# A change to a kernel

A Trainium2 kernel in raw Bass. Each change is traced through the code before it is run; then its result is given, and at the end why.

## The kernel

This version passes the check below. Parts that the changes do not touch are left out, as marked.

~~~python
from contextlib import ExitStack
import numpy as np
import concourse.bass as bass
from concourse import mybir
F32 = mybir.dt.float32
F32R = mybir.dt.float32r
BF16 = mybir.dt.bfloat16
ALU = mybir.AluOpType
ACT = mybir.ActivationFunctionType
AX_X = mybir.AxisListType.X
P = 128
EPS = 1e-5
MASKED = 1e30
LN_FLOOR = 60
BANK = 512
def need(engine, semaphore, count):
    if not isinstance(count, int) or count > 0:
        engine.wait_ge(semaphore, count)
def macaron_kernel(nc, x_in, w_qkv, w_proj, q_w, k_w, y_w, gate_w, gate_b, w_up_a, w_up_b, w_down, out):
    T, C = x_in.shape
    H = w_qkv.shape[0]
    D = P
    E = gate_w.shape[1]
    J = w_down.shape[0]
    INTER = J // (E + 1)
    TB = T // P
    CC = C // P
    JT = -(-J // P)
    JPAD = JT * P
    JTAIL = J - (JT - 1) * P
    HB = TB // 2
    HT = T // 2
    assert (T, C, D) == (1024, 256, 128) and HT == BANK
    SLOPE = [2.0 ** (-8.0 / H * (h + 1)) for h in range(2)]
    SLOPE_STEP = 2.0 ** (-8.0 / H * 2)
    QSCALE = -float(D) ** -0.5
    CHUNKS = [[(c, min(4, t + 1 - c)) for c in range(0, t + 1, 4)] for t in range(TB)]
    FIRST = [sum(len(CHUNKS[u]) for u in range(t)) for t in range(TB)]
    NCH = sum(len(c) for c in CHUNKS)
    with ExitStack() as ctx:
        def sb(name, shape, dt=F32):
            return ctx.enter_context(nc.sbuf_tensor(name, shape, dt))
        def sem(name):
            return ctx.enter_context(nc.semaphore(name))
# ... lines 45 to 48 left out
        ROW_AT = [18, 12, 15, 8, 0, 15, 8, 0]
        srow = sb("srow", [P, 21 * P])
        stage_a = srow[:, HB * C:].bitcast(BF16)[:, 0:CC * J].rearrange("p (c j) -> p c j", c=CC)
        PAIR_AT = [8, 0, 8, 0]
# ... lines 53 to 74 left out
        yT_lo = sb("yT_lo", [P, T], F32R)
# ... lines 76 to 79 left out
        expert_of = sb("expert_of", [P, JPAD], F32R)
        xn = [t[:, 0:HB * C].rearrange("p (b c) -> p b c", c=C) for t in (ysq, srow)]
        cwT = qT_hi[:, 0, :]
        gt, eq = (ysq[:, k * TB * E * E:(k + 1) * TB * E * E].rearrange("p (b f) -> p b f", f=E) for k in range(2))
        flat = qkv[:, :, :].rearrange("p b d -> p (b d)")
        LAG = 4
        SRING = LAG + 1
# ... lines 87 to 89 left out
        HRING = 3
# ... lines 91 to 94 left out
        bn = sb("bn", [P, TB, 6])
        mv = sb("mv", [P, TB, 2])
        lnv = sb("lnv", [P, TB])
        rstd = sb("rstd", [P, TB])
        qk_ss = sb("qk_ss", [P, 2, HB * 2])
        qk_ln = sb("qk_ln", [P, 2, HB * 2])
# ... lines 101 to 109 left out
        q_scale = sb("q_scale", [P, 1])
        k_scale = sb("k_scale", [P, 1])
        y_scale = sb("y_scale", [P, 1])
        epst = sb("epst", [P, 1])
        slope_step = sb("slope_step", [P, 1])
        carrier = sb("carrier", [P, 1])
        gw = sb("gw", [P, CC, E])
        gw2 = sb("gw2", [P, CC, 2 * E], F32R)
        gb = sb("gb", [P, TB * E])
        lower = sb("lower", [P, E, E])
        R = {n: sb("r_" + n, [P, TB * E]) for n in
             ("z", "a", "u", "w", "lw", "d", "i", "rd", "v", "sp", "L", "mn", "s", "b")}
        R |= {"rank": R["d"], "cw": R["w"]}
        ps = ctx.enter_context(nc.psum_tensor("ps", [P, 8, BANK], F32))
        PT_BANK, M_BANK = 2, 4
        Y_BANK = (7, 6)
        X_BANK = (6, 7)
        A_BANKS, B_BANKS, G_BANK, ACC_BANK = (0, 1, 6), (2, 3, 7), 4, 6
        scores = ps[:, 0:2, :].rearrange("p a t -> p (a t)")
        y_sums = ps[:, X_BANK[0], 0:TB]
        s_x = [sem(f"s_x{i}") for i in range(2)]
        s_small = sem("s_small")
        s_in_a, s_in_b, s_in_d = sem("s_in_a"), sem("s_in_b"), sem("s_in_d")
        s_w = [sem(f"s_w{i}") for i in range(2)]
        s_wp = [sem(f"s_wp{i}") for i in range(2)]
        s_expert = sem("s_expert")
        s_out = sem("s_out")
        s_zeroed, s_const = sem("s_zeroed"), sem("s_const")
        s_cwzero, s_cwone = sem("s_cwzero"), sem("s_cwone")
        s_escratch, s_eof, s_dist, s_cast_d = sem("s_escratch"), sem("s_eof"), sem("s_dist"), sem("s_cast_d")
        s_alibi = sem("s_alibi")
        s_sq, s_qkn = sem("s_sq"), sem("s_qkn")
        s_xn_pool = sem("s_xn_pool")
        s_wlo, s_wplo, s_vlo = sem("s_wlo"), sem("s_wplo"), sem("s_vlo")
        s_cast_a = sem("s_cast_a")
        s_lnv, s_rstd, s_xThi = sem("s_lnv"), sem("s_rstd"), sem("s_xThi")
        s_rt_act, s_cwhi = sem("s_rt_act"), sem("s_cwhi")
        s_silu, s_hhi = sem("s_silu"), sem("s_hhi")
        s_exp, s_pthi, s_row = sem("s_exp"), sem("s_pthi"), sem("s_row")
        s_qkln, s_qkr, s_xhi, s_vhi = sem("s_qkln"), sem("s_qkr"), sem("s_xhi"), sem("s_vhi")
        s_yhi, s_ysq, s_yln, s_yf = sem("s_yhi"), sem("s_ysq"), sem("s_yln"), sem("s_yf")
        s_whi, s_wphi = sem("s_whi"), sem("s_wphi")
        s_cast_b, s_gw, s_qs = sem("s_cast_b"), sem("s_gw"), sem("s_qs")
        s_bn, s_mv, s_xn, s_xTlo = sem("s_bn"), sem("s_mv"), sem("s_xn"), sem("s_xTlo")
        s_rt_dve, s_cwT = sem("s_rt_dve"), sem("s_cwT")
        s_m, s_h, s_hlo, s_acc = sem("s_m"), sem("s_h"), sem("s_hlo"), sem("s_acc")
        s_ttr, s_ptlo, s_qkss, s_xlo = sem("s_ttr"), sem("s_ptlo"), sem("s_qkss"), sem("s_xlo")
        s_ylo, s_ye, s_yt, s_pjadd = sem("s_ylo"), sem("s_ye"), sem("s_yt"), sem("s_pjadd")
        s_xtr, s_logit, s_cwtr = sem("s_xtr"), sem("s_logit"), sem("s_cwtr")
        s_a, s_b, s_g, s_down = sem("s_a"), sem("s_b"), sem("s_g"), sem("s_down")
        s_scored, s_pt, s_pv, s_qkv = sem("s_scored"), sem("s_pt"), sem("s_pv"), sem("s_qkv")
        s_xt, s_pj, s_yss = sem("s_xt"), sem("s_pj"), sem("s_yss")
        RT_DVE, RT_ACT = 22, 5
        block = ctx.enter_context(nc.Block())
        KB, QB, KA, QA = range(4)
        def xuse(i, pos):
            return 2 + 4 * i + pos
        def pair_part(pT, t, b0, nb):
            at = PAIR_AT[t // 2] + b0
            return pT[:, at:at + nb, (t % 2) * P:(t % 2 + 1) * P]
        def chunk_bank(t, c, nb):
            return ps[:, PT_BANK + (FIRST[t] + c) % 2, 0:nb * P].rearrange("p (b k) -> p b k", k=P)
        def ab_slot(u):
            return u if u < 3 else (u + 1) % 2
        def ab_before(u):
            return u - 3 if u < 5 else u - 2
        def half_columns(half):
            return slice(half * HT, (half + 1) * HT)
        def run_heads(engine, body):
            for i in (-1, 0, 1):
                body(i, i // 2, i % 2)
            with engine.Fori(1, H // 2 - 1) as it:
                body(2 * it, it, 0)
                body(2 * it + 1, it, 1)
            for i in (H - 2, H - 1, H):
                body(i, i // 2, i % 2)
        def qk_steps(attention):
            return (HB, HB + 1) if attention else (HB - 1, HB)
        def parts(i):
            if not isinstance(i, int):
                return True, True, True, True
            return 0 <= i < H, i + 1 < H, i >= 1, i + 2 < H
        @block.sync
        def _(sp):
            def load_down():
                sp.dma_start(stage_d[:, 0:JT - 1, :],
                             w_down[0:(JT - 1) * P, :].rearrange("(t p) c -> p t c", p=P)).then_inc(s_in_d, 16)
            def load_down_tail():
                sp.dma_start(stage_d[0:JTAIL, JT - 1, :], w_down[(JT - 1) * P:, :]).then_inc(s_in_d, 16)
            sp.dma_start(x[:, 0:HB, :], x_in[0:HT, :].rearrange("(b p) c -> p b c", p=P)).then_inc(s_x[0], 16)
            sp.dma_start(x[:, HB:, :], x_in[HT:, :].rearrange("(b p) c -> p b c", p=P)).then_inc(s_x[1], 16)
            for dst, src in ((gw[:, :, :], gate_w.rearrange("(c p) e -> p c e", p=P)), (gb[:, :], gate_b),
                             (q_w_sb[:, :], q_w), (k_scale[:, :], k_w), (y_scale[:, :], y_w)):
                sp.dma_start(dst, src).then_inc(s_small, 16)
            sp.dma_start(stage_b, w_up_b.rearrange("(c p) j -> p c j", p=P)).then_inc(s_in_b, 16)
            load_down()
            sp.wait_ge(s_zeroed, 3)
            load_down_tail()
            sp.dma_start(stage_a, w_up_a.rearrange("(c p) j -> p c j", p=P)).then_inc(s_in_a, 16)
            sp.wait_ge(s_eof, 2)
            sp.dma_start(expert_of[32:32 + E + 1, :].bitcast(F32), expert_of[0:E + 1, :].bitcast(F32)).then_inc(s_expert, 16)
            def load_w(n, slot):
                need(sp, s_wlo, n - 1)
                sp.dma_start(wraw[:, slot, :, :], w_qkv[n, :, :, :]).then_inc(s_w[slot], 16)
            def load_wp(n, slot):
                need(sp, s_wplo, n - 1)
                sp.dma_start(wpraw[:, slot, :], w_proj[n, :, :]).then_inc(s_wp[slot], 16)
            sp.wait_ge(s_cast_d, 1)
            for n in range(2):
                load_w(n, n)
                load_wp(n, n)
            for n in (2, 3):
                load_w(n, n % 2)
            with sp.Fori(2, H // 2) as it:
                for slot in range(2):
                    load_w(2 * it + slot, slot)
                    load_wp(2 * it + slot - 2, slot)
            for n in (H - 2, H - 1):
                load_wp(n, n % 2)
            sp.wait_ge(s_zeroed, 4)
            load_down()
            load_down_tail()
            for half in range(2):
                sp.wait_ge(s_acc, 2 * 3 + 2 * half)
                sp.dma_start(out[half * HT:(half + 1) * HT, :].rearrange("(b p) c -> p b c", p=P),
                             x[:, half * HB:(half + 1) * HB, :]).then_inc(s_out, 16)
            sp.wait_ge(s_out, 32)
        @block.gpsimd
        def _(pool):
# ... lines 239 to 252 left out
            def clear_combine_rows(f):
                need(pool, s_qkss, 2 * H * f)
                pool.memset(cw_rows[:, :, :], 0.0).then_inc(s_cwzero, 1)
                pool.wait_ge(s_cwzero, f + 1)
                for r in (0, 32):
                    last = pool.memset(cw_rows[:, :, r + E:r + E + 1], 1.0)
                last.then_inc(s_cwone, 1)
# ... lines 260 to 264 left out
                pool.wait_ge(s_escratch, 2 * n + 1)
                pool.affine_select(out=expert_f[:, 0:k], in_=expert_f[:, 0:k], compare_op=ALU.is_ge, fill=0.0,
                                   base=lo, pattern=[[1, k]], channel_multiplier=-INTER).then_inc(s_escratch, 1)
                pool.wait_ge(s_escratch, 2 * n + 2)
                pool.affine_select(out=expert_of[:, lo:lo + k], in_=expert_f[:, 0:k], compare_op=ALU.is_ge, fill=0.0,
                                   base=INTER - 1 - lo, pattern=[[-1, k]], channel_multiplier=INTER).then_inc(s_eof, 1)
            pool.wait_ge(s_in_d, 32)
            pool.tensor_copy(down[:, :, :], stage_d[:, :, :]).then_inc(s_cast_d, 1)
            pool.wait_ge(s_cast_b, 1)
            dist = alibi[:, 1, :]
            pool.iota(dist, pattern=[[-1, T]], base=T - P, channel_multiplier=1,
                      allow_small_or_imprecise_dtypes=True).then_inc(s_dist, 1)
            pool.wait_ge(s_dist, 1)
            pool.affine_select(out=dist, in_=dist, compare_op=ALU.is_ge, fill=MASKED, base=T - P,
                               pattern=[[-1, T]], channel_multiplier=1).then_inc(s_dist, 1)
            pool.wait_ge(s_dist, 2)
            pool.tensor_scalar(alibi[:, 0, :], dist, SLOPE[0], None, ALU.mult).then_inc(s_alibi, 1)
            pool.tensor_scalar(dist, dist, SLOPE[1], None, ALU.mult).then_inc(s_alibi, 1)
            def split_w(n, slot):
                pool.wait_ge(s_whi, n + 1)
                pool.tensor_tensor(w_lo[:, :, :], wraw[:, slot, :, :], w_hi[:, :, :].bitcast(F32), ALU.subtract)\
                    .then_inc(s_wlo, 1)
            def square_qk(n, half):
                pool.wait_ge(s_row, TB * n + HB * (half + 1))
                need(pool, s_qkss, 2 * n + half)
                qk = qkv[:, half * HB:(half + 1) * HB, 0:2 * D]
                pool.tensor_tensor(sq[:, :, :], qk, qk, ALU.mult).then_inc(s_sq, 1)
            def scale_qk(n, half):
                pool.wait_ge(s_qkr, 2 * n + half + 1)
                qk = qkv[:, half * HB:(half + 1) * HB, 0:2 * D].rearrange("p b (a d) -> p b a d", a=2)
                r = qk_r[:, half, :].rearrange("p (b a) -> p b a", a=2).unsqueeze(3).to_broadcast([P, HB, 2, D])
                pool.tensor_tensor(qk, qk, r, ALU.mult).then_inc(s_qkn, 1)
            def normalise(m):
                pool.wait_ge(s_rstd, m + 1)
                for b in range(HB):
                    tb = m % 2 * HB + b
                    last = pool.tensor_scalar(xn[m % 2][:, b, :], x[:, tb, :], mv[:, tb, 0:1], rstd[:, tb:tb + 1],
                                              ALU.subtract, ALU.mult)
                last.then_inc(s_xn_pool, 1)
            split_w(0, 0)
            normalise(2)
            step_t = slope_step[:, :]
            def body(i, it, par):
                att, nxt, prev, after = parts(i)
                n = i + 1
                if prev and nxt:
                    pool.wait_ge(s_ttr, TB * i)
                    pool.tensor_tensor(alibi[:, 1 - par, :], alibi[:, 1 - par, :], step_t.to_broadcast([P, T]), ALU.mult)\
                        .then_inc(s_alibi, 1)
                if nxt:
                    square_qk(n, 0)
                if prev:
                    pool.wait_ge(s_wphi, i)
                    pool.tensor_tensor(wp_lo[:, :], wpraw[:, 1 - par, :], wp_hi[:, :].bitcast(F32), ALU.subtract)\
                        .then_inc(s_wplo, 1)
                if nxt:
                    scale_qk(n, 0)
                    square_qk(n, 1)
                    pool.wait_ge(s_vhi, n + 1)
                    pool.tensor_tensor(v_lo[:, 1 - par, :, :], qkv[:, :, 2 * D:3 * D],
                                       v_hi[:, 1 - par, :, :].bitcast(F32), ALU.subtract).then_inc(s_vlo, 1)
                if after:
                    split_w(i + 2, par)
                if nxt:
                    scale_qk(n, 1)
            run_heads(pool, body)
            normalise(4)
            pool.wait_ge(s_wlo, H)
            pool.wait_ge(s_wplo, H)
            pool.memset(stage_d[:, JT - 1, :], 0.0).then_inc(s_zeroed, 1)
            clear_combine_rows(1)
            pool.wait_ge(s_scored, TB * H)
            pool.wait_ge(s_in_d, 64)
            pool.tensor_copy(down[:, :, :], stage_d[:, :, :]).then_inc(s_cast_d, 1)
        @block.scalar
        def _(act):
            def norm_factors(m):
                half = slice(m % 2 * HB, (m % 2 + 1) * HB)
                act.wait_ge(s_mv, m + 1)
                act.activation(lnv[:, half], mv[:, half, 1], ACT.Ln, bias=epst[:, :]).then_inc(s_lnv, 1)
                act.wait_ge(s_lnv, m + 1)
                act.activation(rstd[:, half], lnv[:, half], ACT.Exp, scale=-0.5).then_inc(s_rstd, 1)
            def stream_hi(m):
                for c in range(CC):
                    act.wait_ge(s_xtr, CC * m + c + 1)
                    act.activation(xT_hi[:, c, half_columns(m % 2)], ps[:, 2 * (m % 2) + c, :], ACT.Copy)\
                        .then_inc(s_xThi, 1)
            def ffn(f):
                base = RT_DVE * f
                for n, (name, src, func, scale, after_dve) in enumerate((
                        ("a", "z", ACT.Abs, 1.0, 2), ("u", "a", ACT.Exp, -1.0, 2), ("lw", "w", ACT.Ln, 1.0, 3),
                        ("L", "sp", ACT.Ln, 1.0, 12), ("s", "L", ACT.Exp, 0.5, 14))):
                    act.wait_ge(s_rt_dve, base + after_dve)
                    if n == 1:
                        act.wait_ge(s_rt_act, RT_ACT * f + 1)
                    act.activation(R[name][:, :], R[src][:, :], func, scale=scale).then_inc(s_rt_act, 1)
                act.preload_act_table_set("silu_and_others")
                def hi(d):
                    g = 2 * JT * f + d
                    act.wait_ge(s_h, g + 1)
                    need(act, s_down, g - HRING + 1)
                    act.activation(hT_hi[:, g % HRING, :], ff_h[:, g % 2, :], ACT.Copy).then_inc(s_hhi, 1)
# ... lines 367 to 389 left out
            def split_w(n, slot, use):
                act.wait_ge(s_w[slot], 16 * (use + 1))
                need(act, s_qkv, TB * n)
                act.activation(w_hi[:, :, :], wraw[:, slot, :, :], ACT.Copy).then_inc(s_whi, 1)
# ... lines 394 to 400 left out
            def exp(i, par, t):
                act.wait_ge(s_ttr, TB * i + t + 1)
                row = srow[:, P * ROW_AT[t]:P * (ROW_AT[t] + t + 1)]
                act.activation(row, row, ACT.Exp, bias=neg_max[:, par, t:t + 1], scale=-1.0,
                               accum_out=row_sum[:, par, t:t + 1]).then_inc(s_exp, 1)
            def qkv_row(n, tb):
                act.wait_ge(s_qkv, TB * n + tb + 1)
                if tb == 0:
                    need(act, s_vlo, n)
                act.activation(qkv[:, tb, :], ps[:, M_BANK + tb % 2, 0:3 * D], ACT.Copy).then_inc(s_row, 1)
            def pt_hi(i, t):
                for c, (b0, nb) in enumerate(CHUNKS[t]):
                    ch = NCH * i + FIRST[t] + c
                    act.wait_ge(s_pt, ch + 1)
                    act.activation(pair_part(pT_hi, t, b0, nb), chunk_bank(t, c, nb), ACT.Copy).then_inc(s_pthi, 1)
            def x_hi(use, half, dst, scale):
                act.wait_ge(s_xt, use + 1)
                act.activation(dst, ps[:, X_BANK[half], :], ACT.Copy, scale=scale[:, :]).then_inc(s_xhi, 1)
            def half_of(tile, par, half):
                return tile[:, par, half * HT:(half + 1) * HT]
            def qk_rsqrt(n, half):
                act.wait_ge(s_qkss, 2 * n + half + 1)
                act.activation(qk_ln[:, half, :], qk_ss[:, half, :], ACT.Ln, scale=1.0 / D, bias=epst[:, :])\
                    .then_inc(s_qkln, 1)
                act.wait_ge(s_qkln, 2 * n + half + 1)
                act.activation(qk_r[:, half, :], qk_ln[:, half, :], ACT.Exp, scale=-0.5).then_inc(s_qkr, 1)
            def y_hi(h, half):
                act.wait_ge(s_pv, 2 * h + half + 1)
                need(act, s_pj, 4 * (h - 1) + 2 * half + 2)
                act.activation(yT_hi[:, half_columns(half)], ps[:, Y_BANK[half], :], ACT.Copy, scale=y_scale[:, :])\
                    .then_inc(s_yhi, 1)
                need(act, s_yss, h)
                act.activation(ysq[:, half_columns(half)], ps[:, Y_BANK[half], :], ACT.Square).then_inc(s_ysq, 1)
            def y_rsqrt(h):
                act.wait_ge(s_yt, h + 1)
                act.activation(y_ln[:, :], y_t[:, :], ACT.Ln).then_inc(s_yln, 1)
                act.wait_ge(s_yln, h + 1)
                act.activation(y_f[:, :], y_ln[:, :], ACT.Exp, scale=-0.5).then_inc(s_yf, 1)
            act.wait_ge(s_qs, 1)
            def body(i, it, par):
                att, nxt, prev, after = parts(i)
                n = i + 1
                for t in range(TB):
                    if not (att or prev) and t == 1:
                        norm_factors(3)
                    if not (att or prev) and t == 2:
                        stream_hi(3)
                        qk_rsqrt(n, 0)
                    if att:
                        pt_hi(i, t)
                    if nxt and t < HB:
                        qkv_row(n, 2 * t)
                    if att and t < 2:
                        dst, pos, scale = ((kT_hi, KB, k_scale), (qT_hi, QB, q_scale))[t]
                        x_hi(xuse(i, pos), 1, half_of(dst, par, 1), scale)
                    if nxt and t in qk_steps(att):
                        dst, pos, scale = ((kT_hi, KA, k_scale), (qT_hi, QA, q_scale))[qk_steps(att).index(t)]
                        x_hi(xuse(i, pos), 0, half_of(dst, 1 - par, 0), scale)
                    if nxt and t == 4:
                        act.wait_ge(s_row, TB * (n + 1))
                        act.activation(v_hi[:, 1 - par, :, :], qkv[:, :, 2 * D:3 * D], ACT.Copy).then_inc(s_vhi, 1)
                    if after and t == 5:
                        split_w(i + 2, par, it + 1)
                    if att and t < TB - 3:
                        exp(i, par, t + 2)
                    if att and t == TB - 2:
                        exp(i, par, t + 1)
                    if nxt and t < HB:
                        qkv_row(n, 2 * t + 1)
                    if nxt and t == 7:
                        qk_rsqrt(n, 1)
                    if att and t == 7:
                        y_hi(i, 0)
                    if nxt and t >= TB - 2:
                        exp(n, 1 - par, t - (TB - 2))
                    if prev and t == 1:
                        wp_use = it - 1 + (par + 1) // 2
                        act.wait_ge(s_wp[1 - par], 16 * (wp_use + 1))
                        need(act, s_pj, 4 * (i - 1))
                        act.activation(wp_hi[:, :], wpraw[:, 1 - par, :], ACT.Copy).then_inc(s_wphi, 1)
                    if nxt and att and t == 2:
                        qk_rsqrt(n, 0)
                    if prev and t == 2:
                        y_hi(i - 1, 1)
                    if prev and t == 3:
                        y_rsqrt(i - 1)
            run_heads(act, body)
# ... lines 488 to 493 left out
        def _(dve):
            def prepare_small():
                dve.wait_ge(s_small, 80)
                dve.tensor_copy(gw2[:, :, 0:E], gw[:, :, :]).then_inc(s_gw, 1)
                dve.tensor_scalar(q_scale[:, :], q_w_sb[:, :], QSCALE, None, ALU.mult).then_inc(s_qs, 1)
                dve.wait_ge(s_gw, 1)
                dve.tensor_tensor(gw2[:, :, E:2 * E], gw[:, :, :], gw2[:, :, 0:E].bitcast(F32), ALU.subtract)\
                    .then_inc(s_gw, 1)
            def norm_stats(m):
                blocks = range(m % 2 * HB, (m % 2 + 1) * HB)
                if m < 2:
                    dve.wait_ge(s_x[m], 16)
                for tb in blocks:
                    last = dve.bn_stats(bn[:, tb, :], x[:, tb, :])
                last.then_inc(s_bn, 1)
                dve.wait_ge(s_bn, m + 1)
                for tb in blocks:
                    last = dve.bn_aggr(mv[:, tb, :], bn[:, tb, :])
                last.then_inc(s_mv, 1)
            def normalise(m):
                dve.wait_ge(s_rstd, m + 1)
                for b in range(HB):
                    tb = m % 2 * HB + b
                    last = dve.tensor_scalar(xn[m % 2][:, b, :], x[:, tb, :], mv[:, tb, 0:1], rstd[:, tb:tb + 1],
                                             ALU.subtract, ALU.mult)
                last.then_inc(s_xn, 1)
            def stream_lo(m):
                for c in range(CC):
                    dve.wait_ge(s_xThi, CC * m + c + 1)
                    dst = (slice(None), c, half_columns(m % 2))
                    dve.tensor_tensor(xT_lo[dst], ps[:, 2 * (m % 2) + c, :], xT_hi[dst].bitcast(F32), ALU.subtract)\
                        .then_inc(s_xTlo, 1)
            def ffn(f):
                def gate(u):
                    g = 2 * JT * f + u
                    dve.wait_ge(s_silu, g + 1)
                    dve.wait_ge(s_b, g + 1)
                    need(dve, s_h, g - SRING + 1)
                    dve.tensor_tensor(ff_m[:, g % SRING, :], ps[:, B_BANKS[ab_slot(u)], :], ff_s[:, g % SRING, :],
                                      ALU.mult).then_inc(s_m, 1)
                steps = [RT_DVE * f]
                def step(instruction, wait=True):
                    instruction.then_inc(s_rt_dve, 1)
                    steps[0] += 1
                    if wait:
                        dve.wait_ge(s_rt_dve, steps[0])
                def after_act(n):
                    dve.wait_ge(s_rt_act, RT_ACT * f + n)
# ... lines 542 to 548 left out
                after_act(2)
                step(dve.tensor_scalar(r["w"], r["u"], 1.0, None, ALU.add))
                step(dve.tensor_scalar(r["d"], r["w"], -1.0, None, ALU.add))
                step(dve.tensor_scalar(r["i"], r["d"], 0.0, None, ALU.is_equal))
                step(dve.tensor_tensor(r["d"], r["d"], r["i"], ALU.add))
                step(dve.reciprocal(r["rd"], r["d"]))
                after_act(3)
                step(dve.tensor_tensor(r["lw"], r["lw"], r["i"], ALU.add))
                step(dve.tensor_tensor(r["v"], r["u"], r["lw"], ALU.mult))
                step(dve.tensor_tensor(r["v"], r["v"], r["rd"], ALU.mult))
                step(dve.scalar_tensor_tensor(r["sp"], r["z"], 0.0, r["v"], ALU.max, ALU.add))
                step(dve.tensor_scalar(r["sp"], r["sp"], 2.0 ** -LN_FLOOR, None, ALU.max))
                step(dve.tensor_scalar(r["mn"], r["z"], LN_FLOOR * float(np.log(2.0)), 0.0, ALU.add, ALU.min))
                after_act(4)
# ... lines 563 to 573 left out
                eq3 = eq[:, :, :].rearrange("p (b e) f -> p b (e f)", b=TB)
                step(dve.tensor_tensor(eq3, eq3, first, ALU.mult))
                step(dve.tensor_tensor(gt[:, :, :], gt[:, :, :], eq[:, :, :], ALU.add))
                gate(1)
                step(dve.tensor_reduce(r["rank"], gt[:, :, :], AX_X, ALU.add))
                step(dve.scalar_tensor_tensor(r["cw"], r["rank"], 2.0, r["s"], ALU.is_lt, ALU.mult))
                dve.wait_ge(s_cwone, f + 1)
                cw = R["cw"][:, :].rearrange("p (b e) -> p b e", b=TB)
# ... lines 582 to 586 left out
                for half in range(2):
                    dve.wait_ge(s_cwhi, 2 * f + half + 1)
                    low = cwT[32:64, half_columns(half)]
                    dve.tensor_tensor(low, ps[32:64, G_BANK + half, :], low.bitcast(F32), ALU.subtract)\
                        .then_inc(s_cwT, 1)
                def weigh(d):
                    g = 2 * JT * f + d
                    dve.wait_ge(s_m, g + 1)
                    dve.wait_ge(s_g, g + 1)
                    need(dve, s_hlo, g - 1)
                    dve.tensor_tensor(ff_h[:, g % 2, :], ps[:, G_BANK + g % 2, :], ff_m[:, g % SRING, :], ALU.mult)\
                        .then_inc(s_h, 1)
                def lo(d):
                    g = 2 * JT * f + d
                    dve.wait_ge(s_hhi, g + 1)
                    dve.tensor_tensor(hT_lo[:, g % HRING, :], ff_h[:, g % 2, :],
                                      hT_hi[:, g % HRING, :].bitcast(F32), ALU.subtract).then_inc(s_hlo, 1)
                def add_half(half):
                    dve.wait_ge(s_down, 2 * JT * f + JT * (half + 1))
                    for k in range(2):
                        rows = x[:, half * HB + 2 * k:half * HB + 2 * k + 2, :].rearrange("p b c -> p (b c)")
                        dve.scalar_tensor_tensor(rows, ps[:, ACC_BANK + k, :], 0.5, rows, ALU.mult, ALU.add)\
                            .then_inc(s_acc, 1)
                for step_ in range(LAG, 2 * JT + LAG):
                    d = step_ - LAG
                    if step_ < 2 * JT:
                        gate(step_)
                    weigh(d)
                    if d:
                        lo(d - 1)
                    if d == JT + 1:
                        add_half(0)
                    if f == 0 and d == JT + 3:
                        dve.wait_ge(s_acc, 2)
                        norm_stats(2)
                    if f == 0 and step_ == 2 * JT + 1:
                        stream_lo(2)
                lo(2 * JT - 1)
                add_half(1)
            dve.wait_ge(s_const, 3)
            for m in range(2):
                norm_stats(m)
                if m == 0:
                    prepare_small()
                normalise(m)
            stream_lo(0)
            stream_lo(1)
            dve.wait_ge(s_in_b, 16)
            dve.tensor_copy(up_b[:, :, 0:J], stage_b).then_inc(s_cast_b, 1)
            ffn(0)
            dve.wait_ge(s_acc, 4)
            norm_stats(3)
            normalise(3)
            stream_lo(3)
            def bias_and_min(i, par, t):
                dve.wait_ge(s_scored, TB * i + t + 1)
                if t == 0:
                    dve.wait_ge(s_alibi, i + 1)
                u = t - 3
                need(dve, s_pt, NCH * i + FIRST[u] + len(CHUNKS[u]) if u >= 0
                     else NCH * (i - 1) + FIRST[TB + u] + len(CHUNKS[TB + u]))
                dve.memset(carrier[:, :], 0.0)
                k = P * (t + 1)
                dve.tensor_tensor_reduce(out=srow[:, P * ROW_AT[t]:P * ROW_AT[t] + k], in0=scores[:, 0:k], in1=alibi[:, par, T - k:T],
                                         scale=1.0, scalar=3e38, op0=ALU.add, op1=ALU.min,
                                         accum_out=neg_max[:, par, t:t + 1]).then_inc(s_ttr, 1)
            def pt_lo(i, t, chunks=(0, 1)):
                for c, (b0, nb) in enumerate(CHUNKS[t]):
                    if c not in chunks:
                        continue
                    ch = NCH * i + FIRST[t] + c
                    dve.wait_ge(s_pthi, ch + 1)
                    dve.tensor_tensor(pair_part(pT_lo, t, b0, nb), chunk_bank(t, c, nb),
                                      pair_part(pT_hi, t, b0, nb).bitcast(F32), ALU.subtract).then_inc(s_ptlo, 1)
            def x_lo(use, half, dst, hi, scale):
                dve.wait_ge(s_xhi, use + 1)
                dve.scalar_tensor_tensor(dst, ps[:, X_BANK[half], :], scale[:, :], hi.bitcast(F32), ALU.mult, ALU.subtract)\
                    .then_inc(s_xlo, 1)
            def half_of(tile, par, half):
                return tile[:, par, half * HT:(half + 1) * HT]
            def qk_sum(n, half):
                dve.wait_ge(s_sq, 2 * n + half + 1)
                dve.tensor_reduce(qk_ss[:, half, :], sq[:, :, :].rearrange("p b (a d) -> p (b a) d", a=2), AX_X,
                                  ALU.add).then_inc(s_qkss, 1)
            def y_lo(h, half):
                dve.wait_ge(s_yhi, 2 * h + half + 1)
                dve.wait_ge(s_ysq, 2 * h + half + 1)
                dst = (slice(None), half_columns(half))
                dve.scalar_tensor_tensor(yT_lo[dst], ps[:, Y_BANK[half], :], y_scale[:, :], yT_hi[dst].bitcast(F32),
                                         ALU.mult, ALU.subtract).then_inc(s_ylo, 1)
            def y_norm(h, par):
                sums = row_sum[:, par, :]
                dve.scalar_tensor_tensor(y_e[:, :], sums, EPS, sums, ALU.mult, ALU.mult).then_inc(s_ye, 1)
                dve.wait_ge(s_yss, h + 1)
                dve.wait_ge(s_ye, h + 1)
                dve.scalar_tensor_tensor(y_t[:, :], y_sums, 1.0 / D, y_e[:, :],
                                         ALU.mult, ALU.add).then_inc(s_yt, 1)
            def add_projection(h, u):
                dve.wait_ge(s_pj, 4 * h + u + 1)
                if u == 0:
                    dve.wait_ge(s_yf, h + 1)
                for k in range(2):
                    rows = x[:, 2 * u + k, :]
                    last = dve.scalar_tensor_tensor(rows, ps[:, M_BANK + u % 2, k * C:(k + 1) * C],
                                                    y_f[:, 2 * u + k:2 * u + k + 1], rows, ALU.mult, ALU.add)
                last.then_inc(s_pjadd, 1)
            def body(i, it, par):
                att, nxt, prev, after = parts(i)
                n = i + 1
                for t in range(TB):
                    if nxt and t == 7:
                        bias_and_min(n, 1 - par, 1)
                    if att and t < 7:
                        pt_lo(i, t)
                    if att and t == 7:
                        pt_lo(i, t, (0,))
                    if prev and t == 7:
                        add_projection(i - 1, 2)
                    if att and t == 7:
                        pt_lo(i, t, (1,))
                    if att and t < TB - 2:
                        bias_and_min(i, par, t + 2)
                    if att and t < 2:
                        lo, hi, pos, scale = ((kT_lo, kT_hi, KB, k_scale), (qT_lo, qT_hi, QB, q_scale))[t]
                        x_lo(xuse(i, pos), 1, half_of(lo, par, 1), half_of(hi, par, 1), scale)
                    if nxt and t in qk_steps(att):
                        lo, hi, pos, scale = ((kT_lo, kT_hi, KA, k_scale), (qT_lo, qT_hi, QA, q_scale))[
                            qk_steps(att).index(t)]
                        x_lo(xuse(i, pos), 0, half_of(lo, 1 - par, 0), half_of(hi, 1 - par, 0), scale)
                    if nxt and t == 2:
                        qk_sum(n, 0)
                    if prev and t == 2:
                        y_lo(i - 1, 1)
                    if prev and t == 3:
                        y_norm(i - 1, 1 - par)
                    if nxt and t == 6:
                        bias_and_min(n, 1 - par, 0)
                        qk_sum(n, 1)
                    if att and t == 7:
                        y_lo(i, 0)
                    if prev and t in (4, 5, 7):
                        add_projection(i - 1, t - HB)
                    if not nxt and prev and not att and t == 5:
                        dve.wait_ge(s_pjadd, 4 * H - 2)
                        norm_stats(4)
            run_heads(dve, body)
            dve.wait_ge(s_pjadd, 4 * H)
            norm_stats(5)
            normalise(5)
            stream_lo(4)
            stream_lo(5)
            ffn(1)
        @block.tensor
        def _(pe):
            pe.wait_ge(s_const, 3)
            def transpose_stream(m):
                if m in (2, 4):
                    pe.wait_ge(s_xn_pool, m // 2)
                else:
                    pe.wait_ge(s_xn, {0: 1, 1: 2, 3: 3, 5: 4}[m])
                for c in range(CC):
                    for b in range(HB):
                        last = pe.transpose(ps[:, 2 * (m % 2) + c, b * P:(b + 1) * P],
                                            xn[m % 2][:, b, c * P:(c + 1) * P], ident[:, :])
                    last.then_inc(s_xtr, 1)
            def ffn(f):
                pe.wait_ge(s_gw, 2)
                for tb in range(TB):
                    if tb % HB == 0:
                        pe.wait_ge(s_xTlo, 2 * (4 * f + tb // HB + 1))
                    for n, (c, part) in enumerate((c, part) for c in range(CC) for part in (xT_hi, xT_lo)):
                        last = pe.matmul(ps[:, G_BANK, tb * 2 * E:(tb + 1) * 2 * E], part[:, c, tb * P:(tb + 1) * P],
                                         gw2[:, c, :], start=n == 0, stop=n == 3)
                last.then_inc(s_logit, 1)
                def product(bank, weights, jt, half):
                    for n, (c, part) in enumerate((c, part) for c in range(CC) for part in (xT_hi, xT_lo)):
                        last = pe.matmul(ps[:, bank, :], weights[:, c, jt * P:(jt + 1) * P],
                                         part[:, c, half * HT:(half + 1) * HT], start=n == 0, stop=n == 3)
                    return last
                def combine_rows():
                    pe.wait_ge(s_rt_dve, RT_DVE * (f + 1))
                    for tb in range(TB):
                        last = pe.transpose(ps[:, G_BANK + tb // HB, (tb % HB) * P:(tb % HB + 1) * P],
                                            cw_rows[:, tb, :], ident[:, :])
                        if tb % HB == HB - 1:
                            last.then_inc(s_cwtr, 1)
                    pe.wait_ge(s_expert, 16)
                def up(g, half, jt):
                    if g == 0:
                        pe.wait_ge(s_cast_a, 1)
                        pe.wait_ge(s_cast_b, 1)
                    u = g - 2 * JT * f
                    if u >= 3:
                        pe.wait_ge(s_silu, 2 * JT * f + ab_before(u) + 1)
                    product(A_BANKS[ab_slot(u)], up_a, jt, half).then_inc(s_a, 1)
                    if u >= 3:
                        pe.wait_ge(s_m, 2 * JT * f + ab_before(u) + 1)
                    product(B_BANKS[ab_slot(u)], up_b, jt, half).then_inc(s_b, 1)
                def spread(g, half, jt):
                    if g - 2 * JT * f < 2:
                        pe.wait_ge(s_cwT, 2 * f + g - 2 * JT * f + 1)
                    else:
                        pe.wait_ge(s_h, g - 1)
                    pe.matmul(ps[:, G_BANK + g % 2, :], expert_of[:, jt * P:(jt + 1) * P],
                              cwT[:, half * HT:(half + 1) * HT], start=True, stop=True).then_inc(s_g, 1)
                def back(g, half, jt):
# ... lines 793 to 797 left out
                    for b in range(HB):
                        for part in (hT_hi, hT_lo):
                            last = pe.matmul(ps[:, ACC_BANK + b // 2, (b % 2) * C:(b % 2 + 1) * C],
                                             part[:, g % HRING, b * P:(b + 1) * P], down[:, jt, :],
                                             start=jt == 0 and part is hT_hi and b % 2 == 0,
                                             stop=jt == JT - 1 and part is hT_lo, skip_group_check=True)
                    last.then_inc(s_down, 1)
                units = [(2 * JT * f + JT * half + jt, half, jt) for half in range(2) for jt in range(JT)]
# ... lines 806 to 822 left out
            def score(i, par, t):
                if t == 0:
                    pe.wait_ge(s_xlo, xuse(i - 1, QA) + 1)
                if t == HB:
                    pe.wait_ge(s_xlo, xuse(i, QB) + 1)
                need(pe, s_ttr, TB * i + t)
                q = slice(t * P, (t + 1) * P)
                for c0 in range(0, t + 1, 4):
                    k = slice(c0 * P, min(t + 1, c0 + 4) * P)
                    for n, (a, b) in enumerate(((qT_hi, kT_hi), (qT_hi, kT_lo), (qT_lo, kT_hi))):
                        last = pe.matmul(scores[:, k], a[:, par, q], b[:, par, k], start=n == 0, stop=n == 2)
                last.then_inc(s_scored, 1)
            def project_qkv(n, tb):
                if tb == 0:
                    pe.wait_ge(s_wlo, n + 1)
                if isinstance(n, int) and n == 0 and tb % HB == 0:
                    if tb:
                        transpose_stream(3)
                    pe.wait_ge(s_xTlo, CC * (3 + tb // HB))
                if tb < 2:
                    need(pe, s_pjadd, 4 * (n - 2) - 1 + tb)
                else:
                    need(pe, s_row, TB * n + tb - 1)
                last_of = 3 * CC - 1
                m = 0
                for c in range(CC):
                    for a, b in ((xT_hi, w_hi), (xT_hi, w_lo), (xT_lo, w_hi)):
                        last = pe.matmul(ps[:, M_BANK + tb % 2, 0:3 * D], a[:, c, tb * P:(tb + 1) * P], b[:, c, :],
                                         start=m == 0, stop=m == last_of)
                        m += 1
                last.then_inc(s_qkv, 1)
            def transpose_p(i, t):
                pe.wait_ge(s_exp, TB * i + t + 1)
                for c, (b0, nb) in enumerate(CHUNKS[t]):
                    need(pe, s_ptlo, NCH * i + FIRST[t] + c - 1)
                    for b in range(nb):
                        last = pe.transpose(ps[:, PT_BANK + (FIRST[t] + c) % 2, b * P:(b + 1) * P],
                                            srow[:, (ROW_AT[t] + b0 + b) * P:(ROW_AT[t] + b0 + b + 1) * P],
                                            ident[:, :])
                    last.then_inc(s_pt, 1)
            def values(i, par, u, part, has_next=True):
                if part == 0:
# ... lines 865 to 867 left out
                    if u == 2:
                        pe.wait_ge(s_xlo, xuse(i, QA) + 1 if has_next else xuse(i, QB) + 1)
                        need(pe, s_yt, i)
                    t = 2 * u + 1
                    pe.wait_ge(s_ptlo, NCH * i + FIRST[t] + len(CHUNKS[t]))
                blocks = 2 * u + 2
                for s in range(part * (u + 1), (part + 1) * (u + 1)):
                    first = P if s == blocks - 1 else 0
                    out_ = ps[:, Y_BANK[u // 2], (u % 2) * 2 * P + first:(u % 2 + 1) * 2 * P]
                    for m, (a, b) in enumerate(((v_hi, pT_hi), (v_hi, pT_lo), (v_lo, pT_hi))):
                        last = pe.matmul(out_, a[:, par, s, :], b[:, PAIR_AT[u] + s, first:],
                                         start=s == 0 and m == 0, stop=s == blocks - 1 and m == 2,
                                         skip_group_check=True)
                if u % 2 and part:
                    last.then_inc(s_pv, 1)
            def sum_squares(h):
                pe.wait_ge(s_ylo, 2 * (h + 1))
                for b in range(TB):
                    last = pe.matmul(y_sums[:, b:b + 1], ysq[:, b * P:(b + 1) * P], ones[:, :],
                                     start=True, stop=True)
                last.then_inc(s_yss, 1)
            def transpose_half(use, half, ready, count, blocks):
                pe.wait_ge(ready, count)
                need(pe, s_xlo, use)
                for b, block_ in enumerate(blocks):
                    last = pe.transpose(ps[:, X_BANK[half], b * P:(b + 1) * P], block_, ident[:, :])
                last.then_inc(s_xt, 1)
            def qk_blocks(half, which):
                return [qkv[:, half * HB + b, which * D:(which + 1) * D] for b in range(HB)]
            def project_y(h, q, rows):
                if q == 0:
                    pe.wait_ge(s_wplo, h + 1)
                if q < 2:
                    need(pe, s_row, rows + q)
                else:
                    need(pe, s_pjadd, 4 * h + q - 1)
                for k in range(2):
                    b = 2 * q + k
                    for m, (a, w) in enumerate(((yT_hi, wp_hi), (yT_hi, wp_lo), (yT_lo, wp_hi))):
                        last = pe.matmul(ps[:, M_BANK + q % 2, k * C:(k + 1) * C], a[:, b * P:(b + 1) * P], w[:, :],
                                         start=m == 0, stop=m == 2)
                last.then_inc(s_pj, 1)
            def body(i, it, par):
                att, nxt, prev, after = parts(i)
                n = i + 1
                for t in range(TB):
                    if att:
                        transpose_p(i, t)
                    if att and t < TB - 2:
                        score(i, par, t + 2)
                    if nxt and t < HB:
                        project_qkv(n, 2 * t)
                    if att and t < 2:
                        if t == 0:
                            need(pe, s_ylo, 2 * (i - 1) + 1)
                        transpose_half(xuse(i, (KB, QB)[t]), 1, s_qkn, 2 * i + 2, qk_blocks(1, 1 - t))
                    if nxt and t in qk_steps(att):
                        if prev and t == 4:
                            pe.wait_ge(s_yt, i)
                        which = qk_steps(att).index(t)
                        transpose_half(xuse(i, (KA, QA)[which]), 0, s_qkn, 2 * n + 1, qk_blocks(0, 1 - which))
                    if nxt and t == 7:
                        score(n, 1 - par, 1)
                    if prev and t >= HB:
                        project_y(i - 1, t - HB, TB * n + 7 if nxt else TB * H - 1)
                    if nxt and t == 6:
                        score(n, 1 - par, 0)
                    if prev and t < 2:
                        values(i - 1, 1 - par, 3, t)
                    if att and t > 1:
                        values(i, par, (t - 2) // 2, t % 2, nxt)
                    if nxt and t < HB:
                        project_qkv(n, 2 * t + 1)
                    if prev and t == 3:
                        sum_squares(i - 1)
            run_heads(pe, body)
            transpose_stream(4)
            transpose_stream(5)
            ffn(1)
def kernel(**inputs):
    import concourse.bacc as bacc
    from concourse.bass_utils import run_bass_kernel_spmd
    g = {k.removeprefix("L0_"): np.asarray(v) for k, v in inputs.items()}
    x = g["attn_x"]
    _, T, C = x.shape
    H, D = 16, P
    E = g["ffn_gate_w"].shape[0]
    def heads(w):
        return w.reshape(C // P, P, H, D).transpose(2, 1, 0, 3)
    def columns(w, shared):
        return np.concatenate([w.reshape(-1, C), shared], axis=0).T
    arrays = {
        "x_in": x.reshape(T, C),
        "w_qkv": np.concatenate([heads(g["attn_Wq"]), heads(g["attn_Wk"]), heads(g["attn_Wv"])], axis=3),
        "w_proj": g["attn_Wproj"].reshape(H, D, C),
        "q_w": g["attn_q_rms_w"].reshape(D, 1),
        "k_w": g["attn_k_rms_w"].reshape(D, 1),
        "y_w": g["attn_subln_w"].reshape(D, 1),
        "gate_w": g["ffn_gate_w"].T,
        "gate_b": np.tile(g["ffn_gate_b"], (P, T // P)),
# ... lines 968 to 973 left out
    aps = [nc.dram_tensor(k, v.shape, mybir.dt.from_np(v.dtype), kind="ExternalInput").ap() for k, v in arrays.items()]
    out = nc.dram_tensor("out", (T, C), F32, kind="ExternalOutput").ap()
# ... lines 976 to 979 left out
~~~

## The check

Each version is built for the chip and then run in the instruction-level simulator with its race detector on. The run must end, and the outputs must be finite and agree with the reference within bounds. A version can fail by a data race, a semaphore race, a deadlock, NaN or inf, wrong values, a read of memory that it has not written, or a refusal by the build. The simulator fills memory that was never written with NaN and refuses most reads of bytes that still belong to an earlier tile.

## Change 1, to the kernel above

~~~diff
--- before.py
+++ after.py
@@ -139,7 +139,6 @@
         s_escratch, s_eof, s_dist, s_cast_d = sem("s_escratch"), sem("s_eof"), sem("s_dist"), sem("s_cast_d")
         s_alibi = sem("s_alibi")
         s_sq, s_qkn = sem("s_sq"), sem("s_qkn")
-        s_xn_pool = sem("s_xn_pool")
         s_wlo, s_wplo, s_vlo = sem("s_wlo"), sem("s_wplo"), sem("s_vlo")
         s_cast_a = sem("s_cast_a")
         s_lnv, s_rstd, s_xThi = sem("s_lnv"), sem("s_rstd"), sem("s_xThi")
@@ -294,15 +293,7 @@
                 qk = qkv[:, half * HB:(half + 1) * HB, 0:2 * D].rearrange("p b (a d) -> p b a d", a=2)
                 r = qk_r[:, half, :].rearrange("p (b a) -> p b a", a=2).unsqueeze(3).to_broadcast([P, HB, 2, D])
                 pool.tensor_tensor(qk, qk, r, ALU.mult).then_inc(s_qkn, 1)
-            def normalise(m):
-                pool.wait_ge(s_rstd, m + 1)
-                for b in range(HB):
-                    tb = m % 2 * HB + b
-                    last = pool.tensor_scalar(xn[m % 2][:, b, :], x[:, tb, :], mv[:, tb, 0:1], rstd[:, tb:tb + 1],
-                                              ALU.subtract, ALU.mult)
-                last.then_inc(s_xn_pool, 1)
             split_w(0, 0)
-            normalise(2)
             step_t = slope_step[:, :]
             def body(i, it, par):
                 att, nxt, prev, after = parts(i)
@@ -328,7 +319,6 @@
                 if nxt:
                     scale_qk(n, 1)
             run_heads(pool, body)
-            normalise(4)
             pool.wait_ge(s_wlo, H)
             pool.wait_ge(s_wplo, H)
             pool.memset(stage_d[:, JT - 1, :], 0.0).then_inc(s_zeroed, 1)
@@ -619,6 +609,8 @@
                     if f == 0 and d == JT + 3:
                         dve.wait_ge(s_acc, 2)
                         norm_stats(2)
+                    if f == 0 and step_ == 2 * JT:
+                        normalise(2)
                     if f == 0 and step_ == 2 * JT + 1:
                         stream_lo(2)
                 lo(2 * JT - 1)
@@ -730,6 +722,7 @@
                         dve.wait_ge(s_pjadd, 4 * H - 2)
                         norm_stats(4)
             run_heads(dve, body)
+            normalise(4)
             dve.wait_ge(s_pjadd, 4 * H)
             norm_stats(5)
             normalise(5)
@@ -740,10 +733,7 @@
         def _(pe):
             pe.wait_ge(s_const, 3)
             def transpose_stream(m):
-                if m in (2, 4):
-                    pe.wait_ge(s_xn_pool, m // 2)
-                else:
-                    pe.wait_ge(s_xn, {0: 1, 1: 2, 3: 3, 5: 4}[m])
+                pe.wait_ge(s_xn, m + 1)
                 for c in range(CC):
                     for b in range(HB):
                         last = pe.transpose(ps[:, 2 * (m % 2) + c, b * P:(b + 1) * P],
@@ -928,8 +918,9 @@
                         transpose_half(xuse(i, (KA, QA)[which]), 0, s_qkn, 2 * n + 1, qk_blocks(0, 1 - which))
                     if nxt and t == 7:
                         score(n, 1 - par, 1)
-                    if prev and t >= HB:
-                        project_y(i - 1, t - HB, TB * n + 7 if nxt else TB * H - 1)
+                    if prev and t in ((4, 5, 6, 7) if att else (1, 2, 4, 5)):
+                        q = (t - HB if att else (1, 2, 4, 5).index(t))
+                        project_y(i - 1, q, TB * n + 7 if nxt else TB * H - 1)
                     if nxt and t == 6:
                         score(n, 1 - par, 0)
                     if prev and t < 2:
~~~

### Trace

1. The hunks in order.
   - The semaphore `s_xn_pool` goes.
   - Pool loses `normalise`, its call `normalise(2)` after `split_w(0, 0)`, and its call `normalise(4)` after `run_heads`. This touches `xn[0]` (in `ysq`), `x`, `mv`, `rstd` and the waits on `s_rstd`.
   - Vector gains `normalise(2)` at `step_ == 2 * JT` of `ffn(0)`, and `normalise(4)` after `run_heads(dve, body)`.
   - `transpose_stream` now waits `s_xn >= m + 1`.
   - In the last body (`prev`, not `att`, so i = H = 16), `project_y` moves from t = 4, 5, 6, 7 to t = 1, 2, 4, 5. This touches `yT_hi`, `yT_lo`, `wp_hi`, `wp_lo`, PSUM banks 4 and 5, `s_wplo`, `s_row`, `s_pjadd` and `s_pj`.

2. The `s_xn` count. Vector now runs `normalise` for m = 0, 1 at the start, 2 inside `ffn(0)`, 3 after it, 4 after the heads, then 5. Each adds one, so the value after m is m + 1, which is what `transpose_stream` waits for. No reference to `s_xn_pool` remains in the printed lines. The count agrees.

3. Could `normalise(2)` come before its statistics? `norm_stats(2)` runs at d = JT + 3, which is step JT + 7. `normalise(2)` runs at step 2·JT, and stands later in the body. The order holds when JT >= 7. JT comes from the input shapes, which are not printed. The `srow` view bounds J at 1664, so JT <= 13, which allows it. The wait `dve.wait_ge(s_rstd, m + 1)` covers the factors. Where Scalar runs `norm_factors(2)`, and where PE runs `transpose_stream(2)`, is left out. `stream_lo(2)` follows at step 2·JT + 1, after the new write. Nothing printed blocks it.

4. Does `normalise(2)` overwrite `ysq` still in use as `gt` and `eq`? The printed uses of those are Vector instructions of the routing steps, each followed by a wait on `s_rt_dve`, except where `step` is called otherwise in unseen lines. The last printed read feeds `rank`, and that step waits. Stream 0's transposes from `xn[0]` precede `ffn(0)` through `s_xtr`, `s_xThi` and `s_xTlo`. Operands are the same SBUF tiles with scalar columns, legal on Vector.

5. `normalise(4)` writes `ysq`, last read by `sum_squares(15)`. `y_norm(15)` on Vector waits `s_yss >= 16` at t = 3 of the last body, earlier on the same queue. The `x` blocks 0 to 3 are written by `add_projection(15, 0)` and `(15, 1)`, and `norm_stats(4)` waits `s_pjadd >= 62` behind them. Then `s_rstd >= 5` is met by Scalar. That move closes.

6. Pool after removal. The `s_rstd >= 5` wait left with `normalise(4)`. What follows waits on `s_wlo`, `s_wplo`, `s_qkss`, `s_cwzero`, `s_scored` and `s_in_d`. The aliases of `stage_d`, `cw_rows` and `down` are in left-out lines, so they cannot be settled here.

7. Now `project_y` in body 16, with h = 15. PE's order there is:
   - t = 0: `values(15, 1, 3, 0)`.
   - t = 1: `project_y(15, 0)`, then `values(15, 1, 3, 1)`.
   - t = 2: `project_y(15, 1)`.
   - t = 3: `sum_squares(15)`.
   - t = 4 and 5: q = 2 and 3.

   Before the change all four came after `sum_squares(15)`, whose `pe.wait_ge(s_ylo, 2 * (h + 1))` demands `s_ylo >= 32`. For q = 0 and 1 that wait is now later in the queue.

8. What do q = 0 and 1 wait for themselves? For q = 0 there is `s_wplo >= 16` and `s_row >= 127`; for q = 1 there is `s_row >= 128`. The row counts were reached when head 15's qkv rows were copied, in body 14. Neither names `s_ylo` or `s_pjadd`.

9. Is `yT_hi` half 0 ready? `s_wplo = 16` needs `s_wphi = 16`, which Scalar posts at t = 1 of body 16, after `y_hi(15, 0)` at t = 7 of body 15. The Trainium skill's PSUM page calls Scalar's queue strict FIFO, so that side has an ordering argument.

10. Is `yT_lo` half 0 ready? It is written by Vector's `y_lo(15, 0)` at t = 7 of body 15. The chain behind `s_wplo = 16` passes through Scalar and Pool, and reaches Vector only through `s_pj >= 60`, hence `project_y(14, 3)` and `s_pjadd >= 58`, which is `add_projection(14, 1)` at t = 5. That is earlier than `y_lo(15, 0)`. Could `values(15, 1, 3, 0)` help? Its printed wait is `s_ptlo` up to the last chunk of head 15. Vector at t = 7 issues `pt_lo` chunk 0, `add_projection(14, 2)`, `pt_lo` chunk 1, then `y_lo(15, 0)`, then `add_projection(14, 3)`. The last `s_ptlo` therefore precedes `y_lo(15, 0)`. PE may read `yT_lo[:, 0:256]` while Vector writes it, with no printed wait between them. Three lines of `values` are left out and are not guessed at.

11. Do the banks close? Bank 4 for q = 0 was last read by `add_projection(14, 2)`, which sits before the last `pt_lo` chunk on Vector, so the `s_ptlo` wait at t = 0 stands behind it. Bank 5 for q = 1 was last written by `project_y(14, 3)` and is read by `add_projection(14, 3)`, after `y_lo(15, 0)`. The wait that once covered that read was again `s_ylo >= 32`, because `y_lo(15, 1)` follows it on Vector. Now q = 1 waits only `s_row >= 128`. `project_qkv`, whose `s_pjadd` wait protects the banks in the bodies where it runs, does not run since `nxt` is false. So PE can write bank 5 while Vector reads it. The PSUM page says the hardware does not arbitrate such a meeting. This is a second unordered pair, same-bank as well.

12. q = 2 at t = 4 and q = 3 at t = 5 stand after `sum_squares` and wait `s_pjadd >= 61` and `>= 62`, given by `add_projection(15, 0)` and `(15, 1)`. Those need `s_yf`, which comes through `s_yss`, already issued by PE. Scalar's `wp_hi` precedes its wait for `s_pv`, so moving q = 0 ahead of `values` part 1 makes no cycle. No hang appears there.

13. Weighing. The `s_xn` renumbering and both moved `normalise` calls hold in the printed lines. The early projections do not: q = 0 and 1 lose the `s_ylo` wait that ordered both `yT_lo` and bank 5. Timing may still give right numbers, but the race detector should report accesses that no semaphore orders. A data race in the last body is the expected first failure. Unseen lines in `values` and `ffn` leave a small margin.

Verdict before the run: it fails with a data race (chance of passing: 5 in 100).

### Result

The version failed with a data race.

~~~text
RaceCondition: Single-core race (core 0)
READ(yT_lo) without proper synchronization with prior op WRITE(yT_lo) which is DVE instruction #1018, but this READ is only synchronized with DVE instructions through #1017.
Prior Instruction I-2559 : DVE TensorScalarPtr wait:S[s_ysq]>=31 out=[dt.float32r@yT_lo_set:[[1024, 128], [1, 512]]] in=[dt.float32@ps_set+3584:[[4096, 128], [1, 512]], dt.float32@y_scale_set:[[1, 128], [1, 1]], dt.float32@yT_hi_set:[[1024, 128], [1, 512]]] op0=AluOpType.mult reverse0=False op1=AluOpType.subtract reverse1=False apply_transpose=False is_tensor_scalar_addr=False is_scalar_tensor_tensor=True is_tensor_tensor_scan=False negate_second_output=False  update:S[s_ylo]++1
Current Instruction I-5437 :  PE Matmult out=[dt.float32@ps_set+2048:[[4096, 128], [1, 256]]] in=[dt.float32r@wp_hi_set:[[256, 128], [1, 256]], dt.float32r@yT_lo_set:[[1024, 128], [1, 128]]] start_tensor_calc=False stop_tensor_calc=True tile_size=(128, 128) tile_position=(0, 0) 
~~~

## Trying a fix

Step 10 already finds this fault, and step 11 its companion on bank 5. DVE #1018, the WRITE of `yT_lo`, is `y_lo(15, 0)`: it waits `s_ysq` >= 31 and raises `s_ylo` to 31. PE I-5437 is `project_y(15, 0)`, ordered only through #1017. A repair can supply `s_ylo` >= 2h + 1 for q = 0 and `s_pjadd` >= 4h for q = 1.

~~~diff
--- before.py
+++ after.py
@@ -888,7 +888,8 @@
                 if q == 0:
                     pe.wait_ge(s_wplo, h + 1)
+                    pe.wait_ge(s_ylo, 2 * h + 1)
                 if q < 2:
                     need(pe, s_row, rows + q)
-                else:
+                if q:
                     need(pe, s_pjadd, 4 * h + q - 1)
                 for k in range(2):
~~~

At q = 0 PE waits `s_ylo` >= 31, which also covers `add_projection(14, 2)` on bank 4. At q = 1 it waits `s_pjadd` >= 60, behind `add_projection(14, 3)` on bank 5. Both increments need only PE work issued in body 15 or before, so no cycle forms, and in other bodies earlier waits already cover them. The risk left is a hidden fault after the heads, around `normalise(4)` or Pool's earlier clears over aliases not printed. Chance of passing: 87 in 100.

The patched version passed the check.

The run confirms that the reported race is gone and no deadlock arose; the patched version was not run on a chip. The patch cures the fault and keeps the earlier slots of q = 0 and 1. It gives up their overlap with `y_lo(15, 0)` and `add_projection(14, 3)`. The bank 5 wait is right by the code, but no run tested it alone. The printed code shows no further place to mend.

## Why change 1 failed

The rule is in the Trainium skill's architecture overview: the engines run in parallel, and unsynchronised access to one memory is a real hazard. Before the change, `sum_squares(15)` stood ahead of all four projections, and its `pe.wait_ge(s_ylo, 2 * (h + 1))` protected both the tile and bank 5. A chip could read stale `yT_lo`; timing may hide it (not run).

The trace in hindsight. Steps 10 and 11 decided it, and their counts 58 and 60 recount correctly. One word of step 10 is false: the chain does not reach Vector "only" through `s_pj >= 60`. Ahead of `wp_hi`, Scalar's queue also runs `pt_hi(15, 7)`, whose second chunk stands behind PE's `s_ptlo` wait for `pt_lo(15, 6)`, later than `add_projection(14, 1)`. That too precedes `y_lo(15, 0)`, so the conclusion of step 10 stands. The failing run stopped at the first pair and does not test step 11's pair on bank 5, but the code supports it, and the patched version orders it with `s_pjadd >= 60`. The passing run leaves the moved `normalise` calls in place and supports steps 3 to 6 and 12 in the simulator only. Steps 3, 4, 6 and 10 touched left-out lines and said so; step 5's "met by Scalar" for `s_rstd >= 5` also rests on left-out lines and did not say so.

To carry over. When a block in any engine's queue is moved ahead of another whose wait it silently relied on, list every operand and PSUM bank that wait covered, and find for each a wait or an explicit drain, in the block or earlier in the queue, that still orders it directly or through a chain.
